# A change to a kernel

A Trainium2 kernel in raw Bass. Each change is traced through the code before it is run; then its result is given, and at the end why.

## The inputs

From the reference program:

~~~python
kernel_name = 'mk_adaln_attn_ffn_d1_seqx_r8_685fd6'
~~~

The reference program's inputs, by name, type and shape:

~~~text
x: float32 [128, 32, 256]
cond_2048: float32 [128, 256]
L0_cond_W_ih: float32 [256, 768]
L0_cond_W_hh: float32 [256, 768]
L0_cond_b_ih: float32 [768]
L0_cond_b_hh: float32 [768]
L0_attn_Wq: float32 [256, 256]
L0_attn_bq: float32 [256]
L0_attn_Wk: float32 [256, 256]
L0_attn_bk: float32 [256]
L0_attn_Wv: float32 [256, 256]
L0_attn_bv: float32 [256]
L0_attn_Wo: float32 [256, 256]
L0_attn_bo: float32 [256]
L0_cond2_coupling: float32 [256, 256]
L0_cond2_bias: float32 [256]
L0_ffn_w_gate: float32 [832, 256]
L0_ffn_w_up: float32 [832, 256]
L0_ffn_w_down: float32 [256, 832]
~~~

## The kernel

This version passes the check below. Parts that the changes do not touch are left out, as marked.

~~~python
import math
from contextlib import ExitStack
import concourse.bass as bass
from concourse import mybir
F32 = mybir.dt.float32
BF16 = mybir.dt.bfloat16
FP16 = mybir.dt.float16
F32R = mybir.dt.float32r
ALU = mybir.AluOpType
ACT = mybir.ActivationFunctionType
X = mybir.AxisListType.X
T = 32
B = 128
NI = 832
NK = 7
DT = 0.01
EPSILON = 0.08
ALPHA = 0.7
BETA = 0.8
CLAMP = 20.0
HALF = 1536.0
MAGIC = 12582912.0 + 0x6600
TINY = 1e-5
def bulk_units():
    first = [("gi", 0, m) for m in range(6)]
    at_step = []
    for t in range(T):
        n, i = divmod(t, 2)
        here = [("gi", n + 1, 3 * i + m) for m in range(3)] if n < 15 else []
        here += [("qk", n - 1, 2 * i + m) for m in range(2)] if n > 0 else []
        at_step.append(here)
    last = [("qk", 15, i) for i in range(4)]
    number = {u: i for i, u in enumerate(first + sum(at_step, []) + last)}
    return first, at_step, last, number
def build(nc, xT, condT, wih, whh, bih, bhh, wq, wk, wv, wo, bqkvo, coupT, cbias, wgT, wuT, wdT, out):
    c = DT / 2
    K1 = EPSILON * c
    A = K1 * BETA
    SH = ALPHA / BETA
    n2 = 1 - A + A * A
    n3 = 1 - 2 * A * n2
    U = 3 / K1
    kap = c * K1
    c4 = c / U
    decay = 1 - (A / 3) * (1 + 2 * (1 - A) + 2 * n2 + n3)
    p_of = (1 - A, n2, n3)
    horner = (decay / n3, n3 / (2 * n2), n2 / (1 - A), 2 * (1 - A))
    cube = (c / 3, c / 3, 2 * c / 3, c / 9)
    own = (3 + 3 / c, 3.0, 3.0, 3 + 3 / c)
    of_ps = (c4, c4, 2 * c4, c4 / 3)
    with ExitStack() as ctx:
        def sb(name, shape, dt=F32):
            return ctx.enter_context(nc.sbuf_tensor(name, shape, dt))
        def sem(name):
            return ctx.enter_context(nc.semaphore(name))
        PS = ctx.enter_context(nc.psum_tensor("PS", [128, 8, 512], F32))
        x_s = sb("x_s", [128, 2, T * B])
# ... lines 58 to 69 left out
        ident = sb("ident", [128, 128])
# ... lines 71 to 73 left out
        wmean = sb("wmean", [128, 4])
# ... lines 75 to 78 left out
        two = lambda a: a.rearrange("p (m n) -> p m n", m=2)
        raw = lambda a: a.bitcast(F32R)
        flat = lambda a: a.rearrange("p k n -> p (k n)")
        cm = lambda a, m: a[:, m * 128:(m + 1) * 128]
# ... lines 83 to 102 left out
        PR, PN, PZ = PS[:, 0, 0:256], PS[:, 1, 0:256], PS[:, 2, 0:256]
# ... lines 104 to 108 left out
        PT = [big[:, 2048 + 2048 * r:4096 + 2048 * r].rearrange("p (u n) -> p u n", u=16) for r in range(2)]
# ... lines 110 to 120 left out
        areas = [h_all[:, 2240:4096], h_all[:, 5888:8192], flat(q_s[:, :, :]), big[:, :]]
        def take(n):
            if pos[0] + n > areas[0].shape[1]:
                areas.pop(0)
                pos[0] = 0
            at = pos[0]
            pos[0] += n
            return areas[0][:, at:at + n]
        coupU = halves(take(512))
        id_s2, id_z2, id_z3 = (take(128) for _ in range(3))
        qn = [take(256) for _ in range(2)]
        pn = [take(256) for _ in range(2)]
        qs = [take(256) for _ in range(3)]
        th = take(256)
        w_ = take(256)
        u_ = [take(256) for _ in range(3)]
        W_ = [take(256) for _ in range(3)]
        v1, t1, v2, t2, t3, t4, qu = (take(256) for _ in range(7))
        qf = take(256)
        ob = [take(256) for _ in range(2)]
        sg, hN = take(NI), take(NI)
        hf = take(NK * 128)
        sm_ = take(32)
        mag = take(2)
        qiT = halves(take(128).bitcast(BF16))
        hqT = take(NK * 64).bitcast(BF16).rearrange("p (k n) -> p k n", k=NK)
        bfh = lambda bank, a, n: PS[:, bank, a:a + n // 2].bitcast(FP16)
        low = lambda a: a.bitcast(FP16).rearrange("p (n two) -> p n two", two=2)[:, :, 0]
        PQ, sqP = PS[:, 0:2, 0:128], PS[:, 4, 0:256]
        pg, po, ph = PS[:, 2:4, 0:416], PS[:, 5, 0:256], bfh(7, 0, NK * 128)
        pq, px, pqi = PS[:, 6, 0:256], PS[:, 6, 0:256], bfh(6, 256, 256)
        drive = k_s[:, 0, 1792:3840].rearrange("p (r k n) -> p r k n", r=2, k=2)
        I_at = lambda t: drive[:, t // 4 % 2, :, t % 4 * B:(t % 4 + 1) * B]
        x1n = [k_s[:, 1, 1792 + 256 * r:2048 + 256 * r] for r in range(2)]
        by416 = lambda a: a.rearrange("p (s n) -> p s n", s=2)
        q_at = lambda i, a, n=1: sm_[:, 4 * (i % 4) + a:4 * (i % 4) + a + n]
        h_at = lambda i, a, n=1: sm_[:, 16 + 4 * (i % 4) + a:16 + 4 * (i % 4) + a + n]
        pk = [min(128, NI - k * 128) for k in range(NK)]
        ld_wih = [sem(f"ld_wih{i}") for i in range(3)]
        ld_x0 = [sem("ld_x0a"), sem("ld_x0b")]
# ... lines 161 to 177 left out
        s_mx, s_sm, s_sum, s_ri, s_P, s_PT, s_F, s_add = (
            sem(n) for n in ("s_mx", "s_sm", "s_sum", "s_ri", "s_P", "s_PT", "s_F", "s_add"))
        s_wz, s_abs, s_wsum, s_wmean, s_wrec, s_wup, s_wlow, s_wq, s_wd = (
            sem(n) for n in ("s_wz", "s_abs", "s_wsum", "s_wmean", "s_wrec", "s_wup", "s_wlow", "s_wq", "s_wd"))
        s_q0, s_cb, s_mag, s_cp = sem("s_q0"), sem("s_cb"), sem("s_mag"), sem("s_cp")
        s_x1t, s_x1k, s_dr = sem("s_x1t"), sem("s_x1k"), sem("s_dr")
        s_th, s_sq, s_w, s_ps, s_next, s_seed = (sem(n) for n in ("s_th", "s_sq", "s_w", "s_ps", "s_next", "s_seed"))
        s_t3, s_t4, s_p, s_q = (sem(n) for n in ("s_t3", "s_t4", "s_p", "s_q"))
        s_pu, s_W = ([sem(f"{n}{i}") for i in range(3)] for n in ("s_pu", "s_W"))
        s_v1, s_t1, s_v2, s_t2 = (sem(n) for n in ("s_v1", "s_t1", "s_v2", "s_t2"))
        s_turnq, s_turnqi, s_gate, s_up, s_turnh, s_down = (
            sem(n) for n in ("s_turnq", "s_turnqi", "s_gate", "s_up", "s_turnh", "s_down"))
        s_red, s_inv1, s_s1, s_f1, s_hN, s_mxh, s_inv2, s_s2, s_f2, s_out = (
            sem(n) for n in ("s_red", "s_inv1", "s_s1", "s_f1", "s_hN", "s_mxh", "s_inv2", "s_s2", "s_f2", "s_out"))
        s_qf, s_qiT, s_sg, s_hf, s_hqT = (sem(n) for n in ("s_qf", "s_qiT", "s_sg", "s_hf", "s_hqT"))
        s_st = [sem("s_st0"), sem("s_st1")]
        first, at_step, last, number = bulk_units()
        numbered = {n: u for u, n in number.items()}
        def slot_free(e, u):
            if number[u] >= 5:
                kind, a, b = numbered[number[u] - 5]
                if kind == "gi":
                    e.wait_ge(s_gi, 6 * a + b + 1)
                else:
                    e.wait_ge(s_qk, 4 * a + b + 1)
# ... lines 203 to 241 left out
        def tensor(pe):
# ... lines 243 to 334 left out
            def weight_sum(w):
                pe.wait_ge(s_abs, w + 1)
                pe.matmul(PS[:, 7, w:w + 1], ones[:, :], wsum[:, w:w + 1], start=True, stop=True).then_inc(s_wsum, 1)
# ... lines 338 to 353 left out
            for i in range(10):
# ... lines 355 to 359 left out
                if i >= 2:
                    if i in (5, 6, 7):
                        pe.wait_ge(s_add, 2 * (i - 2))
                        weight_sum(i - 5)
                    project(i - 2, 0)
# ... lines 365 to 368 left out
                if 1 <= i < 8:
                    feats_of(i - 1)
            def add(m, w, x):
                return pe.matmul(PS[:, m, 0:128], w, x, start=False, stop=True, skip_group_check=True)
            def coupled(slot):
                pe.wait_ge(s_th, 2 * slot + 1)
                for m in range(2):
                    add(m, coupU[:, 0, m * 128:(m + 1) * 128], cm(th, 0))
                pe.wait_ge(s_th, 2 * slot + 2)
                for m in range(2):
                    add(m, coupU[:, 1, m * 128:(m + 1) * 128], cm(th, 1)).then_inc(s_ps, 1)
            pe.wait_ge(s_cp, 4)
            for t in range(T + 3):
                rk = t < T
                if 0 <= t - 1 < T:
                    i = t - 1
                    if i:
                        pe.wait_ge(s_qiT, i)
                    if i >= 2:
                        pe.wait_ge(s_x1k, i - 1)
                    for k in range(2):
                        pe.wait_ge(s_q, 2 * i + k + 1)
                        r = pe.transpose(cm(pq, k), cm(qn[t % 2], k), ident[:, :])
                    r.then_inc(s_turnq, 1)
                if rk:
                    pe.wait_ge(s_seed, 4 * t + 1)
                    coupled(4 * t)
                if 0 <= t - 3 < T:
                    i = t - 3
                    if i:
                        pe.wait_ge(s_hqT, i)
                    pe.wait_ge(s_hf, i + 1)
                    for k in range(NK):
                        r = pe.transpose(ph[:, k * 128:(k + 1) * 128], low(hf[:, k * 128:(k + 1) * 128]), identh[:, :])
# ... lines 403 to 412 left out
                    r.then_inc(s_up, 1)
                if rk:
                    pe.wait_ge(s_seed, 4 * t + 2)
                    coupled(4 * t + 1)
                if 0 <= t - 1 < T:
                    pe.wait_ge(s_qf, t)
                    for k in range(2):
                        r = pe.transpose(cm(pqi, k), low(cm(qf, k)), identh[:, :])
                    r.then_inc(s_turnqi, 1)
                if 0 <= t - 3 < T:
                    i = t - 3
                    if i:
                        pe.wait_ge(s_out, i)
                    else:
                        pe.wait_ge(s_wd, 2)
                    pe.wait_ge(s_hqT, i + 1)
                    for k in range(NK):
                        r = pe.matmul(po, hqT[0:pk[k], k, :], wd_q[0:pk[k], k, :], start=k == 0, stop=k == NK - 1)
                    r.then_inc(s_down, 1)
                if rk:
                    pe.wait_ge(s_seed, 4 * t + 3)
                    for m in range(2):
                        add(m, id_s2, cm(qs[0], m))
                    coupled(4 * t + 2)
                if 0 <= t - 2 < T:
                    pe.wait_ge(s_qiT, min(t, T))
                    for k in range(2):
                        r = pe.transpose(cm(px, k), x_s[:, k, (t - 2) * B:(t - 1) * B], ident[:, :])
                    r.then_inc(s_x1t, 1)
                if rk:
                    pe.wait_ge(s_seed, 4 * t + 4)
                    for m in range(2):
                        add(m, id_z2, cm(qs[0], m))
                    for m in range(2):
                        add(m, id_z3, cm(qs[1], m))
                    coupled(4 * t + 3)
                if 0 <= t - 1 < T:
                    i = t - 1
                    if i:
                        pe.wait_ge(s_hN, 2 * i)
                    else:
                        pe.wait_ge(s_wq, 1)
                    pe.wait_ge(s_qiT, i + 1)
                    for g in range(2):
                        for k in range(2):
# ... lines 458 to 460 left out
        def scalar(ac):
            def gi_out(u):
                kind, n, m = u
                if n == 0 and m == 0:
                    ac.wait_ge(s_bg, 2)
                ac.wait_ge(s_bulk, number[u] + 1)
                ac.activation(gi[:, n % 2, m, :], bulk_bank(u), ACT.Identity, bias=bg[:, m:m + 1]).then_inc(s_gi, 1)
            for u in first:
                gi_out(u)
# ... lines 470 to 485 left out
            def keep_values(i, hf):
                if i >= 2 and hf == 0:
                    ac.wait_ge(s_pv, i - 1)
                ac.wait_ge(s_Vp, 2 * i + hf + 1)
                ac.activation(Vs[i % 2][:, 2 * hf:2 * hf + 2, :].rearrange("p g n -> p (g n)"), PS[:, 4, :],
                              ACT.Copy).then_inc(s_V, 1)
            def keep_scores(i):
                if i:
                    ac.wait_ge(s_sm, i)
                else:
                    ac.wait_ge(s_hb, T)
                ac.wait_ge(s_S, i + 1)
                for r in quads:
                    o = ac.activation(Sc[r], banks[r, :, r], ACT.Copy, scale=0.5)
                o.then_inc(s_sc, 1)
            def keep_feats(i):
                four = lambda a, kk: a[:, kk, :].rearrange("p (g n) -> p g n", g=4)
                if 0 < i < 7:
                    ac.wait_ge(s_o, 2 * i)
                ac.wait_ge(s_pv, i + 1)
                for kk in range(2):
                    o = ac.activation(raw(four(f_hi[i], kk)), feats[:, :, kk, :], ACT.Identity,
                                      bias=ba[:, 2, kk:kk + 1])
                o.then_inc(s_fhi, 1)
            def weight_abs(w):
                ac.wait_ge(ld_wd if w == 2 else ld_w[w], 32 if w == 2 else 16)
                if w == 1:
                    ac.wait_ge(s_Vp, 8)
                if w == 2:
                    ac.wait_ge(s_wz, 1)
                    ac.wait_ge(s_Vp, 10)
                ac.activation(w_dst[w], w_src[w], ACT.Abs, accum_out=wsum[:, w:w + 1]).then_inc(s_abs, 1)
# ... lines 518 to 532 left out
            def drive_block(n, k):
                ac.activation(drive[:, n % 2, k, :], x_s[:, k, n * 512:(n + 1) * 512], ACT.Identity,
                              bias=cb[:, k:k + 1], scale=U).then_inc(s_dr, 1)
            def stage(slot):
                s = slot % 4
                src = qn[slot // 4 % 2] if s == 0 else qs[s - 1]
                for m in range(2):
                    if slot == 0:
                        ac.wait_ge(s_q0, 1)
                    elif s == 0:
                        ac.wait_ge(s_q, slot // 2 - 1 + m)
                    else:
                        ac.wait_ge(s_next, 2 * slot - 1 + m)
                    ac.activation(cm(th, m), cm(src, m), ACT.Tanh).then_inc(s_th, 1)
                ac.activation(sqP, src, ACT.Square, scale=math.sqrt(cube[s])).then_inc(s_sq, 1)
            ac.wait_ge(s_cb, 1)
            ac.wait_ge(s_add, 16)
            for k in range(2):
                drive_block(0, k)
            for t in range(T + 3):
                rk = t < T
                if rk:
                    stage(4 * t)
                if 0 <= t - 2 < T:
                    i = t - 2
                    ac.wait_ge(s_f1, i + 1)
                    ac.wait_ge(s_gate, i + 1)
                    ac.activation(by416(sg), pg, ACT.Silu, scale=q_at(i, 2)).then_inc(s_sg, 1)
                if rk:
                    stage(4 * t + 1)
                if 0 <= t - 1 < T:
                    i = t - 1
                    if i == 0:
                        ac.wait_ge(s_mag, 2)
                    ac.wait_ge(s_s1, i + 1)
                    ac.activation(qf, pq, ACT.Identity, scale=q_at(i, 1), bias=mag[:, 0:1]).then_inc(s_qf, 1)
                if 0 <= t - 3 < T:
                    ac.wait_ge(s_turnh, t - 2)
                    ac.activation(hqT, ph.rearrange("p (k n) -> p k n", k=NK), ACT.Copy, bias=-HALF).then_inc(s_hqT, 1)
                if rk:
                    stage(4 * t + 2)
                if 0 <= t - 1 < T:
                    ac.wait_ge(s_turnqi, t)
                    ac.activation(qiT, pqi.rearrange("p (k n) -> p k n", k=2), ACT.Copy, bias=-HALF).then_inc(s_qiT, 1)
                n, k = divmod(t + 3, 4)
                if k < 2 and n < 8:
                    if n >= 2:
                        ac.wait_ge(s_W[2], 4 * n - 4)
                    drive_block(n, k)
                if rk:
                    stage(4 * t + 3)
                if 0 <= t - 2 < T:
                    i = t - 2
                    if i >= 2:
                        ac.wait_ge(s_out, i - 1)
                    ac.wait_ge(s_x1t, i + 1)
                    ac.activation(x1n[i % 2], px, ACT.Copy).then_inc(s_x1k, 1)
                    ac.wait_ge(s_s2, i + 1)
                    ac.activation(hf[:, 0:NI], hN, ACT.Identity, scale=h_at(i, 1), bias=mag[:, 0:1]).then_inc(s_hf, 1)
        def vector(ve):
            ve.wait_ge(ld_b, 32)
            ve.tensor_tensor(bg[:, 0:4], bi[:, 0:4], bh[:, 0:4], ALU.add).then_inc(s_bg, 1)
            ve.tensor_copy(bg[:, 4:6], bi[:, 4:6]).then_inc(s_bg, 1)
            for i in range(3):
                ve.wait_ge(ld_wih[i], 16)
            ve.tensor_copy(raw(wih_hi), wih_s).then_inc(s_wih, 1)
            ve.wait_ge(ld_x0[1], 32)
            ve.tensor_copy(raw(x_hi[1]), x_s[:, :, 256:512]).then_inc(s_x1, 1)
            ve.wait_ge(s_x1, 1)
            ve.tensor_tensor(raw(x_lo[1]), x_s[:, :, 256:512], x_hi[1], ALU.subtract).then_inc(s_x1, 1)
            ve.wait_ge(s_wih, 1)
            ve.tensor_tensor(raw(wih_lo), wih_s, wih_hi, ALU.subtract).then_inc(s_wih, 1)
            ve.wait_ge(ld_wqk, 32)
            ve.tensor_copy(raw(wqk_hi), wqk_s).then_inc(s_wqk, 1)
            ve.wait_ge(s_wqk, 1)
            ve.tensor_tensor(raw(wqk_lo), wqk_s, wqk_hi, ALU.subtract).then_inc(s_wqk, 1)
            def qk_out(u):
                kind, j, i = u
                w, m = divmod(i, 2)
                dst = (q_s, k_s)[w][:, m, :].rearrange("p (b t) -> p t b", t=T)[:, 2 * j:2 * j + 2, :]
                if j == 0 and i == 0:
                    ve.wait_ge(ld_ba, 16)
                ve.wait_ge(s_bulk, number[u] + 1)
                ve.tensor_scalar(dst, bulk_bank(u).rearrange("p (t b) -> p t b", t=2), ba[:, w, m:m + 1], None,
                                 ALU.add).then_inc(s_qk, 1)
            for t in range(T):
                n, col = t // 2, t % 2 * B
# ... lines 620 to 674 left out
            def maximum(i):
                ve.wait_ge(s_sc, i + 1)
                ve.tensor_reduce(mx, Sc, X, ALU.max).then_inc(s_mx, 1)
                if i:
                    ve.wait_ge(s_e, i)
                ve.wait_ge(s_mx, i + 1)
                ve.tensor_tensor(Sm, Sc, bc(mx), ALU.subtract).then_inc(s_sm, 1)
            def normal(i):
                ve.wait_ge(s_e, i + 1)
                ve.tensor_reduce(sm, Ee, X, ALU.add).then_inc(s_sum, 1)
                ve.wait_ge(s_sum, i + 1)
                ve.reciprocal(ri, sm).then_inc(s_ri, 1)
                ve.wait_ge(s_ri, i + 1)
                ve.tensor_tensor(Pn, Ee, bc(ri), ALU.mult).then_inc(s_P, 1)
# ... lines 689 to 697 left out
            def keep_feats(i):
                four = lambda a, kk: a[:, kk, :].rearrange("p (g n) -> p g n", g=4)
                ve.wait_ge(s_fhi, i + 1)
                for kk in range(2):
                    o = ve.scalar_tensor_tensor(raw(four(f_lo[i], kk)), feats[:, :, kk, :], ba[:, 2, kk:kk + 1],
                                                four(f_hi[i], kk), ALU.add, ALU.subtract)
                o.then_inc(s_F, 1)
            def residual(i, m):
                xd = x_s[:, m, :].rearrange("p (t b) -> p t b", b=B)[:, :, 16 * i:16 * i + 16]
                ve.wait_ge(s_o, 2 * i + m + 1)
                ve.scalar_tensor_tensor(xd, PS[:, out_bank(i, m), :].rearrange("p (b t) -> p t b", t=T),
                                        ba[:, 3, m:m + 1], xd, ALU.add, ALU.add).then_inc(s_add, 1)
            def weight_mean(w):
                ve.wait_ge(s_wsum, w + 1)
                ve.tensor_scalar(wmean[:, w:w + 1], PS[:, 7, w:w + 1], 1.0 / (NI * 256), TINY, ALU.mult,
                                 ALU.max).then_inc(s_wmean, 1)
            def weight_scale(w):
                ve.wait_ge(s_wmean, w + 1)
                ve.reciprocal(wscale[:, w:w + 1], wmean[:, w:w + 1]).then_inc(s_wrec, 1)
                ve.wait_ge(s_wrec, w + 1)
                ve.tensor_scalar(w_dst[w], w_src[w], wscale[:, w:w + 1], 0.5, ALU.mult, ALU.is_gt).then_inc(s_wup, 1)
            def weight_lower(w):
                ve.wait_ge(s_wup, w + 1)
                ve.tensor_scalar(w_src[w], w_src[w], wscale[:, w:w + 1], -0.5, ALU.mult, ALU.is_lt).then_inc(s_wlow, 1)
            def weight_half(at):
                ve.wait_ge(s_wlow, 3)
                ve.tensor_tensor(w_dst[2][:, at:at + 896], w_dst[2][:, at:at + 896], w_src[2][:, at:at + 896],
                                 ALU.subtract).then_inc(s_wd, 1)
            for i in range(10):
                if i == 9:
# ... lines 728 to 730 left out
                    ve.tensor_copy(qn[0], condf)
                    ve.tensor_scalar(pn[0], condf, SH, U, ALU.subtract, ALU.mult).then_inc(s_q0, 1)
                    ve.wait_ge(ld_cb, 16)
                    ve.tensor_scalar(cb[:, :], cb[:, :], SH, U, ALU.subtract, ALU.mult).then_inc(s_cb, 1)
                if i == 8:
                    keep_feats(7)
# ... lines 737 to 761 left out
            ve.wait_ge(s_pv, 8)
            ve.memset(mag, MAGIC).then_inc(s_mag, 1)
            ve.memset(hf[:, NI:NK * 128], MAGIC).then_inc(s_mag, 1)
            def seed(slot):
                t, s = divmod(slot, 4)
                q, p = qn[t % 2], pn[t % 2]
                if s == 0:
                    if t:
                        ve.wait_ge(s_p, t)
                    else:
                        ve.wait_ge(s_add, 16)
                    ve.wait_ge(s_dr, 2 * (t // 4) + 2)
                    if t:
                        ve.wait_ge(s_next, 2 * slot)
                    ve.tensor_tensor(PQ, I_at(t), two(p), ALU.subtract).then_inc(s_seed, 1)
                else:
                    k = ((1 - kap) / c4, (1 + 2 * A * kap) / (2 * c4), -(1 + 2 * A * A * kap) / c4)[s - 1]
                    ve.wait_ge(s_W[s - 1], t + 1)
                    ve.wait_ge(s_next, 2 * slot)
                    ve.scalar_tensor_tensor(PQ, two(q), k, two(W_[s - 1]), ALU.mult, ALU.add).then_inc(s_seed, 1)
            def cubic(slot, src):
                s = slot % 4
                ve.wait_ge(s_sq, slot + 1)
                ve.scalar_tensor_tensor(w_, sqP, cube[s] * own[s], src, ALU.subtract, ALU.mult).then_inc(s_w, 1)
            def nexts(slot, dst):
                ve.wait_ge(s_w, slot + 1)
                for m in range(2):
                    ve.wait_ge(s_ps, 2 * slot + m + 1)
                    ve.scalar_tensor_tensor(cm(dst, m), PS[:, m, 0:128], of_ps[slot % 4], cm(w_, m), ALU.mult,
                                            ALU.subtract).then_inc(s_next, 1)
            for t in range(T + 3):
                q = qn[t % 2]
                rk = t < T
                if rk:
                    seed(4 * t)
                if 0 <= t - 1 < T:
                    i = t - 1
                    ve.wait_ge(s_turnq, i + 1)
                    ve.tensor_reduce(q_at(i, 0), pq, X, ALU.max, apply_absolute_value=True).then_inc(s_red, 1)
                    ve.wait_ge(s_red, i + 1)
                    ve.tensor_scalar(q_at(i, 0), q_at(i, 0), TINY, 1.0 / 127.0, ALU.max, ALU.mult).then_inc(s_inv1, 1)
                    ve.wait_ge(s_inv1, i + 1)
                    ve.reciprocal(q_at(i, 1), q_at(i, 0)).then_inc(s_s1, 1)
                    ve.tensor_scalar(q_at(i, 2, 2), wmean[:, 0:2], q_at(i, 0), None, ALU.mult).then_inc(s_f1, 1)
                if rk:
                    cubic(4 * t, q)
                    nexts(4 * t, qs[0])
                if rk:
                    seed(4 * t + 1)
                if t == 0:
                    weight_scale(2)
                if 0 <= t - 2 < T:
                    i = t - 2
                    if i:
                        ve.wait_ge(s_hf, i)
                    ve.wait_ge(s_up, i + 1)
                    for g in range(2):
                        at = slice(g * 416, (g + 1) * 416)
                        ve.scalar_tensor_tensor(hN[:, at], pg[:, g], q_at(i, 3), sg[:, at], ALU.mult,
                                                ALU.mult).then_inc(s_hN, 1)
                if rk:
                    cubic(4 * t + 1, qs[0])
                    nexts(4 * t + 1, qs[1])
                if rk:
                    seed(4 * t + 2)
                if t == 0:
                    weight_lower(2)
                if t < T - 1:
                    ve.wait_ge(s_t2, t + 1)
                    ve.scalar_tensor_tensor(t3, t2, horner[2], qs[1], ALU.mult, ALU.add).then_inc(s_t3, 1)
                if 0 <= t - 2 < T:
                    i = t - 2
                    ve.wait_ge(s_hN, 2 * i + 2)
                    ve.tensor_reduce(h_at(i, 0), hN, X, ALU.max, apply_absolute_value=True).then_inc(s_mxh, 1)
                if rk:
                    cubic(4 * t + 2, qs[1])
                    nexts(4 * t + 2, qs[2])
                if rk:
                    seed(4 * t + 3)
                if 0 <= t - 2 < T:
                    i = t - 2
                    ve.wait_ge(s_mxh, i + 1)
                    ve.tensor_scalar(h_at(i, 0), h_at(i, 0), TINY, 1.0 / 127.0, ALU.max, ALU.mult).then_inc(s_inv2, 1)
                    ve.wait_ge(s_inv2, i + 1)
                    ve.reciprocal(h_at(i, 1), h_at(i, 0)).then_inc(s_s2, 1)
                    ve.tensor_scalar(h_at(i, 2), wmean[:, 2:3], h_at(i, 0), None, ALU.mult).then_inc(s_f2, 1)
                if t == 0:
                    weight_half(0)
                if t < T - 1:
                    ve.wait_ge(s_t3, t + 1)
                    ve.wait_ge(s_next, 8 * t + 6)
                    ve.scalar_tensor_tensor(t4, t3, horner[3], qs[2], ALU.mult, ALU.add).then_inc(s_t4, 1)
                    ve.wait_ge(s_t4, t + 1)
                    ve.tensor_scalar(pn[(t + 1) % 2], t4, (CLAMP - SH) * U, (-CLAMP - SH) * U, ALU.min,
                                     ALU.max).then_inc(s_p, 1)
                if 0 <= t - 3 < T:
                    i = t - 3
                    if i >= 2:
                        ve.wait_ge(s_st[i % 2], 16 * (i // 2))
                    ve.wait_ge(s_f2, i + 1)
                    ve.wait_ge(s_x1k, i + 1)
                    ve.wait_ge(s_down, i + 1)
                    ve.scalar_tensor_tensor(ob[i % 2], po, h_at(i, 2), x1n[i % 2], ALU.mult,
                                            ALU.add).then_inc(s_out, 1)
                if rk:
                    cubic(4 * t + 3, qs[2])
                    nexts(4 * t + 3, qu)
                    for m in range(2):
                        ve.wait_ge(s_next, 8 * t + 7 + m)
                        ve.tensor_scalar(cm(qn[(t + 1) % 2], m), cm(qu, m), CLAMP, -CLAMP, ALU.min,
                                         ALU.max).then_inc(s_q, 1)
                if t == 0:
                    weight_half(896)
        def gpsimd(po_):
            po_.memset(ones[:, :], 1.0).then_inc(s_const, 1)
            po_.memset(ident[:, :], 0.0).then_inc(s_const, 1)
            po_.wait_ge(s_const, 2)
            po_.affine_select(out=ident[:, :], in_=ident[:, :], compare_op=ALU.not_equal, fill=1.0, base=0,
                              pattern=[[-1, 128]], channel_multiplier=1).then_inc(s_const, 1)
            po_.wait_ge(s_const, 3)
            po_.tensor_copy(identh[:, :], ident[:, :]).then_inc(s_const, 1)
            for t in range(T):
                n, col = t // 2, t % 2 * B
# ... lines 885 to 888 left out
                if t < T - 1:
                    po_.wait_ge(s_hi, t + 1)
                    po_.tensor_tensor(raw(lo), hn, hi, ALU.subtract).then_inc(s_hlo, 1)
                if n < 14:
                    at = (n + 2) * 256 + col
                    po_.wait_ge(s_xhi, t + 1)
                    po_.tensor_tensor(raw(x_lo[n % 2][:, :, col:col + B]), x_s[:, :, at:at + B],
                                      x_hi[n % 2][:, :, col:col + B], ALU.subtract).then_inc(s_xlo, 1)
            po_.wait_ge(s_qk, 64)
            po_.wait_ge(s_hb, T)
            for r in range(2):
                po_.memset(PT[r][:, :, :], 0.0).then_inc(s_zero, 1)
            for i in range(9):
                if i < 7:
# ... lines 903 to 906 left out
                    po_.wait_ge(s_vhi, i + 1)
                    po_.tensor_tensor(raw(lo), src, hi, ALU.subtract).then_inc(s_split, 1)
                if i == 6:
                    po_.wait_ge(s_wlow, 1)
                    po_.tensor_tensor(w_dst[0], w_dst[0], w_src[0], ALU.subtract).then_inc(s_wq, 1)
                if i == 8:
                    po_.wait_ge(ld_coup, 16)
                    po_.wait_ge(s_Vp, 16)
                    po_.tensor_scalar(coupU, coup, U, 0.0, ALU.mult, ALU.add).then_inc(s_cp, 1)
                    for dst, f in ((id_s2, -kap / c4), (id_z2, (1 + 2 * A * kap) / c4), (id_z3, (2 - 2 * kap) / c4)):
                        po_.tensor_scalar(dst, ident[:, :], f, 0.0, ALU.mult, ALU.add).then_inc(s_cp, 1)
                    po_.wait_ge(s_wlow, 2)
                    po_.tensor_tensor(w_dst[1], w_dst[1], w_src[1], ALU.subtract).then_inc(s_wq, 1)
            for t in range(T):
                q, p = qn[t % 2], pn[t % 2]
                if t:
                    po_.wait_ge(s_p, t)
                else:
                    po_.wait_ge(s_q0, 1)
                for u, done, f in zip(u_, s_pu, p_of):
                    po_.tensor_scalar(u, p, -f, 0.0, ALU.mult, ALU.add).then_inc(done, 1)
                po_.wait_ge(s_dr, 2 * (t // 4) + 2)
                for u, W, have, done in zip(u_, W_, s_pu, s_W):
                    po_.wait_ge(have, t + 1)
                    po_.tensor_tensor(two(W), two(u), I_at(t), ALU.add).then_inc(done, 1)
                if t < T - 1:
                    po_.tensor_scalar(v1, p, horner[0], 0.0, ALU.mult, ALU.add).then_inc(s_v1, 1)
                    if t:
                        po_.wait_ge(s_q, 2 * t)
                    po_.wait_ge(s_v1, t + 1)
                    po_.tensor_tensor(t1, v1, q, ALU.add).then_inc(s_t1, 1)
                    po_.wait_ge(s_t1, t + 1)
                    po_.tensor_scalar(v2, t1, horner[1], 0.0, ALU.mult, ALU.add).then_inc(s_v2, 1)
                    po_.wait_ge(s_v2, t + 1)
                    po_.wait_ge(s_next, 8 * t + 2)
                    po_.tensor_tensor(t2, v2, qs[0], ALU.add).then_inc(s_t2, 1)
        block = ctx.enter_context(nc.Block())
        block.tensor(tensor)
        block.scalar(scalar)
# ... lines 946 to 948 left out
def kernel(x, cond_2048, L0_cond_W_ih, L0_cond_W_hh, L0_cond_b_ih, L0_cond_b_hh, L0_attn_Wq, L0_attn_bq,
# ... lines 950 to 955 left out
    def cols(b):
        return np.asarray(b).reshape(-1, 128).T
# ... lines 958 to 970 left out
    args = [nc.dram_tensor(k, v.shape, mb.dt.from_np(v.dtype), kind="ExternalInput").ap() for k, v in arrays.items()]
    out = nc.dram_tensor("out", (128, 32, 256), mb.dt.float32, kind="ExternalOutput").ap()
# ... lines 973 to 976 left out
~~~

## The check

Each version is built for the chip and then run in the instruction-level simulator with its race detector on. The run must end, and the outputs must be finite and agree with the reference within bounds. A version can fail by a data race, a semaphore race, a deadlock, NaN or inf, wrong values, a read of memory that it has not written, or a refusal by the build. The simulator fills memory that was never written with NaN and refuses most reads of bytes that still belong to an earlier tile.

## Change 1, to the kernel above

~~~diff
--- before.py
+++ after.py
@@ -127,20 +127,19 @@
             pos[0] += n
             return areas[0][:, at:at + n]
         coupU = halves(take(512))
-        id_s2, id_z2, id_z3 = (take(128) for _ in range(3))
+        id_q1, id_s2, id_z3 = (take(128) for _ in range(3))
         qn = [take(256) for _ in range(2)]
         pn = [take(256) for _ in range(2)]
         qs = [take(256) for _ in range(3)]
         th = take(256)
         w_ = take(256)
-        u_ = [take(256) for _ in range(3)]
-        W_ = [take(256) for _ in range(3)]
-        v1, t1, v2, t2, t3, t4, qu = (take(256) for _ in range(7))
+        u3, uz, W3, WZ, dq, t1, t2, t3, t4 = (take(256) for _ in range(9))
         qf = take(256)
         ob = [take(256) for _ in range(2)]
         sg, hN = take(NI), take(NI)
         hf = take(NK * 128)
-        sm_ = take(32)
+        sm_ = take(64)
+        wvec = take(8)
         mag = take(2)
         qiT = halves(take(128).bitcast(BF16))
         hqT = take(NK * 64).bitcast(BF16).rearrange("p (k n) -> p k n", k=NK)
@@ -148,13 +147,14 @@
         low = lambda a: a.bitcast(FP16).rearrange("p (n two) -> p n two", two=2)[:, :, 0]
         PQ, sqP = PS[:, 0:2, 0:128], PS[:, 4, 0:256]
         pg, po, ph = PS[:, 2:4, 0:416], PS[:, 5, 0:256], bfh(7, 0, NK * 128)
-        pq, px, pqi = PS[:, 6, 0:256], PS[:, 6, 0:256], bfh(6, 256, 256)
+        pq, px, pqi = PS[:, 6, 0:256], PS[:, 5, 256:512], bfh(6, 256, 256)
         drive = k_s[:, 0, 1792:3840].rearrange("p (r k n) -> p r k n", r=2, k=2)
         I_at = lambda t: drive[:, t // 4 % 2, :, t % 4 * B:(t % 4 + 1) * B]
         x1n = [k_s[:, 1, 1792 + 256 * r:2048 + 256 * r] for r in range(2)]
         by416 = lambda a: a.rearrange("p (s n) -> p s n", s=2)
-        q_at = lambda i, a, n=1: sm_[:, 4 * (i % 4) + a:4 * (i % 4) + a + n]
-        h_at = lambda i, a, n=1: sm_[:, 16 + 4 * (i % 4) + a:16 + 4 * (i % 4) + a + n]
+        q_at = lambda i, a, n=1: sm_[:, 8 * (i % 4) + a:8 * (i % 4) + a + n]
+        h_at = lambda i, a, n=1: sm_[:, 32 + 8 * (i % 4) + a:32 + 8 * (i % 4) + a + n]
+        wide = lambda a, n: a.broadcast_to([128, n])
         pk = [min(128, NI - k * 128) for k in range(NK)]
         ld_wih = [sem(f"ld_wih{i}") for i in range(3)]
         ld_x0 = [sem("ld_x0a"), sem("ld_x0b")]
@@ -183,12 +183,12 @@
         s_x1t, s_x1k, s_dr = sem("s_x1t"), sem("s_x1k"), sem("s_dr")
         s_th, s_sq, s_w, s_ps, s_next, s_seed = (sem(n) for n in ("s_th", "s_sq", "s_w", "s_ps", "s_next", "s_seed"))
         s_t3, s_t4, s_p, s_q = (sem(n) for n in ("s_t3", "s_t4", "s_p", "s_q"))
-        s_pu, s_W = ([sem(f"{n}{i}") for i in range(3)] for n in ("s_pu", "s_W"))
-        s_v1, s_t1, s_v2, s_t2 = (sem(n) for n in ("s_v1", "s_t1", "s_v2", "s_t2"))
+        s_u3, s_uz, s_W3, s_WZ, s_dq, s_t1, s_t2 = (
+            sem(n) for n in ("s_u3", "s_uz", "s_W3", "s_WZ", "s_dq", "s_t1", "s_t2"))
         s_turnq, s_turnqi, s_gate, s_up, s_turnh, s_down = (
             sem(n) for n in ("s_turnq", "s_turnqi", "s_gate", "s_up", "s_turnh", "s_down"))
-        s_red, s_inv1, s_s1, s_f1, s_hN, s_mxh, s_inv2, s_s2, s_f2, s_out = (
-            sem(n) for n in ("s_red", "s_inv1", "s_s1", "s_f1", "s_hN", "s_mxh", "s_inv2", "s_s2", "s_f2", "s_out"))
+        s_red, s_tq, s_s1, s_hN, s_mxh, s_thh, s_s2, s_osc, s_out, s_wvec = (
+            sem(n) for n in ("s_red", "s_tq", "s_s1", "s_hN", "s_mxh", "s_thh", "s_s2", "s_osc", "s_out", "s_wvec"))
         s_qf, s_qiT, s_sg, s_hf, s_hqT = (sem(n) for n in ("s_qf", "s_qiT", "s_sg", "s_hf", "s_hqT"))
         s_st = [sem("s_st0"), sem("s_st1")]
         first, at_step, last, number = bulk_units()
@@ -378,14 +378,12 @@
                 for m in range(2):
                     add(m, coupU[:, 1, m * 128:(m + 1) * 128], cm(th, 1)).then_inc(s_ps, 1)
             pe.wait_ge(s_cp, 4)
-            for t in range(T + 3):
+            for t in range(T + 4):
                 rk = t < T
                 if 0 <= t - 1 < T:
                     i = t - 1
                     if i:
                         pe.wait_ge(s_qiT, i)
-                    if i >= 2:
-                        pe.wait_ge(s_x1k, i - 1)
                     for k in range(2):
                         pe.wait_ge(s_q, 2 * i + k + 1)
                         r = pe.transpose(cm(pq, k), cm(qn[t % 2], k), ident[:, :])
@@ -413,6 +411,8 @@
                     r.then_inc(s_up, 1)
                 if rk:
                     pe.wait_ge(s_seed, 4 * t + 2)
+                    for m in range(2):
+                        add(m, id_q1, cm(qn[t % 2], m))
                     coupled(4 * t + 1)
                 if 0 <= t - 1 < T:
                     pe.wait_ge(s_qf, t)
@@ -422,7 +422,8 @@
                 if 0 <= t - 3 < T:
                     i = t - 3
                     if i:
-                        pe.wait_ge(s_out, i)
+                        pe.wait_ge(s_osc, i)
+                        pe.wait_ge(s_x1k, i)
                     else:
                         pe.wait_ge(s_wd, 2)
                     pe.wait_ge(s_hqT, i + 1)
@@ -435,14 +436,18 @@
                         add(m, id_s2, cm(qs[0], m))
                     coupled(4 * t + 2)
                 if 0 <= t - 2 < T:
-                    pe.wait_ge(s_qiT, min(t, T))
+                    i = t - 2
+                    if i == 0:
+                        pe.wait_ge(s_add, 16)
+                    else:
+                        pe.wait_ge(s_x1k, i)
+                    if i >= 2:
+                        pe.wait_ge(s_osc, i - 1)
                     for k in range(2):
-                        r = pe.transpose(cm(px, k), x_s[:, k, (t - 2) * B:(t - 1) * B], ident[:, :])
+                        r = pe.transpose(cm(px, k), x_s[:, k, i * B:(i + 1) * B], ident[:, :])
                     r.then_inc(s_x1t, 1)
                 if rk:
                     pe.wait_ge(s_seed, 4 * t + 4)
-                    for m in range(2):
-                        add(m, id_z2, cm(qs[0], m))
                     for m in range(2):
                         add(m, id_z3, cm(qs[1], m))
                     coupled(4 * t + 3)
@@ -549,15 +554,22 @@
             ac.wait_ge(s_add, 16)
             for k in range(2):
                 drive_block(0, k)
-            for t in range(T + 3):
+            for t in range(T + 4):
                 rk = t < T
                 if rk:
                     stage(4 * t)
                 if 0 <= t - 2 < T:
                     i = t - 2
-                    ac.wait_ge(s_f1, i + 1)
+                    ac.wait_ge(s_tq, i + 1)
                     ac.wait_ge(s_gate, i + 1)
                     ac.activation(by416(sg), pg, ACT.Silu, scale=q_at(i, 2)).then_inc(s_sg, 1)
+                if 0 <= t - 4 < T:
+                    i = t - 4
+                    if i >= 2:
+                        ac.wait_ge(s_st[i % 2], 16 * (i // 2))
+                    ac.wait_ge(s_down, i + 1)
+                    ac.wait_ge(s_x1t, min(i + 2, T))
+                    ac.activation(ob[i % 2], po, ACT.Copy, scale=h_at(i, 2)).then_inc(s_osc, 1)
                 if rk:
                     stage(4 * t + 1)
                 if 0 <= t - 1 < T:
@@ -565,7 +577,7 @@
                     if i == 0:
                         ac.wait_ge(s_mag, 2)
                     ac.wait_ge(s_s1, i + 1)
-                    ac.activation(qf, pq, ACT.Identity, scale=q_at(i, 1), bias=mag[:, 0:1]).then_inc(s_qf, 1)
+                    ac.activation(qf, pq, ACT.Identity, scale=q_at(i, 4), bias=mag[:, 0:1]).then_inc(s_qf, 1)
                 if 0 <= t - 3 < T:
                     ac.wait_ge(s_turnh, t - 2)
                     ac.activation(hqT, ph.rearrange("p (k n) -> p k n", k=NK), ACT.Copy, bias=-HALF).then_inc(s_hqT, 1)
@@ -574,21 +586,25 @@
                 if 0 <= t - 1 < T:
                     ac.wait_ge(s_turnqi, t)
                     ac.activation(qiT, pqi.rearrange("p (k n) -> p k n", k=2), ACT.Copy, bias=-HALF).then_inc(s_qiT, 1)
+                if 0 <= t - 3 < T:
+                    i = t - 3
+                    if i >= 2:
+                        ac.wait_ge(s_out, i - 1)
+                    ac.wait_ge(s_x1t, i + 1)
+                    ac.wait_ge(s_down, i + 1)
+                    ac.activation(x1n[i % 2], px, ACT.Copy).then_inc(s_x1k, 1)
                 n, k = divmod(t + 3, 4)
                 if k < 2 and n < 8:
                     if n >= 2:
-                        ac.wait_ge(s_W[2], 4 * n - 4)
+                        ac.wait_ge(s_seed, 16 * (n - 1) - 3)
+                        ac.wait_ge(s_WZ, 4 * n - 4)
                     drive_block(n, k)
                 if rk:
                     stage(4 * t + 3)
                 if 0 <= t - 2 < T:
                     i = t - 2
-                    if i >= 2:
-                        ac.wait_ge(s_out, i - 1)
-                    ac.wait_ge(s_x1t, i + 1)
-                    ac.activation(x1n[i % 2], px, ACT.Copy).then_inc(s_x1k, 1)
                     ac.wait_ge(s_s2, i + 1)
-                    ac.activation(hf[:, 0:NI], hN, ACT.Identity, scale=h_at(i, 1), bias=mag[:, 0:1]).then_inc(s_hf, 1)
+                    ac.activation(hf[:, 0:NI], hN, ACT.Identity, scale=h_at(i, 4), bias=mag[:, 0:1]).then_inc(s_hf, 1)
         def vector(ve):
             ve.wait_ge(ld_b, 32)
             ve.tensor_tensor(bg[:, 0:4], bi[:, 0:4], bh[:, 0:4], ALU.add).then_inc(s_bg, 1)
@@ -762,23 +778,32 @@
             ve.wait_ge(s_pv, 8)
             ve.memset(mag, MAGIC).then_inc(s_mag, 1)
             ve.memset(hf[:, NI:NK * 128], MAGIC).then_inc(s_mag, 1)
-            def seed(slot):
-                t, s = divmod(slot, 4)
-                q, p = qn[t % 2], pn[t % 2]
-                if s == 0:
-                    if t:
-                        ve.wait_ge(s_p, t)
-                    else:
-                        ve.wait_ge(s_add, 16)
-                    ve.wait_ge(s_dr, 2 * (t // 4) + 2)
-                    if t:
-                        ve.wait_ge(s_next, 2 * slot)
-                    ve.tensor_tensor(PQ, I_at(t), two(p), ALU.subtract).then_inc(s_seed, 1)
+            ve.wait_ge(s_wmean, 3)
+            ve.memset(wvec, 1.0 / 127.0).then_inc(s_wvec, 1)
+            ve.wait_ge(s_wvec, 1)
+            ve.tensor_scalar(wvec[:, 1:3], wmean[:, 0:2], 1.0 / 127.0, None, ALU.mult).then_inc(s_wvec, 1)
+            ve.tensor_scalar(wvec[:, 4:5], wmean[:, 2:3], 1.0 / 127.0, None, ALU.mult).then_inc(s_wvec, 1)
+            def seed_1(t):
+                if t:
+                    ve.wait_ge(s_p, t)
+                    ve.wait_ge(s_next, 8 * t)
                 else:
-                    k = ((1 - kap) / c4, (1 + 2 * A * kap) / (2 * c4), -(1 + 2 * A * A * kap) / c4)[s - 1]
-                    ve.wait_ge(s_W[s - 1], t + 1)
-                    ve.wait_ge(s_next, 2 * slot)
-                    ve.scalar_tensor_tensor(PQ, two(q), k, two(W_[s - 1]), ALU.mult, ALU.add).then_inc(s_seed, 1)
+                    ve.wait_ge(s_add, 16)
+                ve.wait_ge(s_dr, 2 * (t // 4) + 2)
+                ve.tensor_tensor(PQ, I_at(t), two(pn[t % 2]), ALU.subtract).then_inc(s_seed, 1)
+            def seed_2(t):
+                ve.wait_ge(s_next, 8 * t + 2)
+                ve.scalar_tensor_tensor(PQ, two(pn[t % 2]), -(1 - A), I_at(t), ALU.mult, ALU.add).then_inc(s_seed, 1)
+            def seed_3(t):
+                ve.wait_ge(s_W3, t + 1)
+                ve.wait_ge(s_next, 8 * t + 4)
+                ve.scalar_tensor_tensor(PQ, two(qn[t % 2]), (1 + 2 * A * kap) / (2 * c4), two(W3), ALU.mult,
+                                        ALU.add).then_inc(s_seed, 1)
+            def seed_4(t):
+                ve.wait_ge(s_dq, t + 1)
+                ve.wait_ge(s_WZ, t + 1)
+                ve.wait_ge(s_next, 8 * t + 6)
+                ve.scalar_tensor_tensor(PQ, two(dq), 1 / c4, two(WZ), ALU.mult, ALU.add).then_inc(s_seed, 1)
             def cubic(slot, src):
                 s = slot % 4
                 ve.wait_ge(s_sq, slot + 1)
@@ -787,27 +812,38 @@
                 ve.wait_ge(s_w, slot + 1)
                 for m in range(2):
                     ve.wait_ge(s_ps, 2 * slot + m + 1)
-                    ve.scalar_tensor_tensor(cm(dst, m), PS[:, m, 0:128], of_ps[slot % 4], cm(w_, m), ALU.mult,
+                    ve.scalar_tensor_tensor(dst(m), PS[:, m, 0:128], of_ps[slot % 4], cm(w_, m), ALU.mult,
                                             ALU.subtract).then_inc(s_next, 1)
-            for t in range(T + 3):
+            for t in range(T + 4):
                 q = qn[t % 2]
                 rk = t < T
                 if rk:
-                    seed(4 * t)
+                    seed_1(t)
+                if t < T - 1:
+                    if t:
+                        ve.wait_ge(s_q, 2 * t)
+                    else:
+                        ve.wait_ge(s_q0, 1)
+                    ve.scalar_tensor_tensor(t1, pn[t % 2], horner[0], q, ALU.mult, ALU.add).then_inc(s_t1, 1)
                 if 0 <= t - 1 < T:
                     i = t - 1
                     ve.wait_ge(s_turnq, i + 1)
                     ve.tensor_reduce(q_at(i, 0), pq, X, ALU.max, apply_absolute_value=True).then_inc(s_red, 1)
-                    ve.wait_ge(s_red, i + 1)
-                    ve.tensor_scalar(q_at(i, 0), q_at(i, 0), TINY, 1.0 / 127.0, ALU.max, ALU.mult).then_inc(s_inv1, 1)
-                    ve.wait_ge(s_inv1, i + 1)
-                    ve.reciprocal(q_at(i, 1), q_at(i, 0)).then_inc(s_s1, 1)
-                    ve.tensor_scalar(q_at(i, 2, 2), wmean[:, 0:2], q_at(i, 0), None, ALU.mult).then_inc(s_f1, 1)
                 if rk:
                     cubic(4 * t, q)
-                    nexts(4 * t, qs[0])
-                if rk:
-                    seed(4 * t + 1)
+                if 0 <= t - 1 < T:
+                    ve.wait_ge(s_red, t)
+                    if t == 1:
+                        ve.wait_ge(s_wvec, 3)
+                    ve.scalar_tensor_tensor(q_at(i, 1, 3), wide(q_at(i, 0), 3), TINY, wvec[:, 0:3], ALU.max,
+                                            ALU.mult).then_inc(s_tq, 1)
+                if rk:
+                    nexts(4 * t, lambda m: cm(qs[0], m))
+                if 0 <= t - 1 < T:
+                    ve.wait_ge(s_tq, t)
+                    ve.reciprocal(q_at(t - 1, 4), q_at(t - 1, 1)).then_inc(s_s1, 1)
+                if rk:
+                    seed_2(t)
                 if t == 0:
                     weight_scale(2)
                 if 0 <= t - 2 < T:
@@ -821,54 +857,50 @@
                                                 ALU.mult).then_inc(s_hN, 1)
                 if rk:
                     cubic(4 * t + 1, qs[0])
-                    nexts(4 * t + 1, qs[1])
-                if rk:
-                    seed(4 * t + 2)
+                    nexts(4 * t + 1, lambda m: cm(qs[1], m))
+                if t < T - 1:
+                    ve.wait_ge(s_t1, t + 1)
+                    ve.wait_ge(s_next, 8 * t + 2)
+                    ve.scalar_tensor_tensor(t2, t1, horner[1], qs[0], ALU.mult, ALU.add).then_inc(s_t2, 1)
+                if rk:
+                    seed_3(t)
                 if t == 0:
                     weight_lower(2)
-                if t < T - 1:
-                    ve.wait_ge(s_t2, t + 1)
-                    ve.scalar_tensor_tensor(t3, t2, horner[2], qs[1], ALU.mult, ALU.add).then_inc(s_t3, 1)
                 if 0 <= t - 2 < T:
                     i = t - 2
                     ve.wait_ge(s_hN, 2 * i + 2)
                     ve.tensor_reduce(h_at(i, 0), hN, X, ALU.max, apply_absolute_value=True).then_inc(s_mxh, 1)
                 if rk:
                     cubic(4 * t + 2, qs[1])
-                    nexts(4 * t + 2, qs[2])
-                if rk:
-                    seed(4 * t + 3)
                 if 0 <= t - 2 < T:
-                    i = t - 2
                     ve.wait_ge(s_mxh, i + 1)
-                    ve.tensor_scalar(h_at(i, 0), h_at(i, 0), TINY, 1.0 / 127.0, ALU.max, ALU.mult).then_inc(s_inv2, 1)
-                    ve.wait_ge(s_inv2, i + 1)
-                    ve.reciprocal(h_at(i, 1), h_at(i, 0)).then_inc(s_s2, 1)
-                    ve.tensor_scalar(h_at(i, 2), wmean[:, 2:3], h_at(i, 0), None, ALU.mult).then_inc(s_f2, 1)
+                    ve.scalar_tensor_tensor(h_at(i, 1, 2), wide(h_at(i, 0), 2), TINY, wvec[:, 3:5], ALU.max,
+                                            ALU.mult).then_inc(s_thh, 1)
+                if rk:
+                    nexts(4 * t + 2, lambda m: cm(qs[2], m))
+                if 0 <= t - 2 < T:
+                    ve.wait_ge(s_thh, i + 1)
+                    ve.reciprocal(h_at(i, 4), h_at(i, 1)).then_inc(s_s2, 1)
+                if rk:
+                    seed_4(t)
                 if t == 0:
                     weight_half(0)
                 if t < T - 1:
+                    ve.wait_ge(s_t2, t + 1)
+                    ve.wait_ge(s_next, 8 * t + 4)
+                    ve.scalar_tensor_tensor(t3, t2, horner[2], qs[1], ALU.mult, ALU.add).then_inc(s_t3, 1)
                     ve.wait_ge(s_t3, t + 1)
                     ve.wait_ge(s_next, 8 * t + 6)
                     ve.scalar_tensor_tensor(t4, t3, horner[3], qs[2], ALU.mult, ALU.add).then_inc(s_t4, 1)
                     ve.wait_ge(s_t4, t + 1)
                     ve.tensor_scalar(pn[(t + 1) % 2], t4, (CLAMP - SH) * U, (-CLAMP - SH) * U, ALU.min,
                                      ALU.max).then_inc(s_p, 1)
-                if 0 <= t - 3 < T:
-                    i = t - 3
-                    if i >= 2:
-                        ve.wait_ge(s_st[i % 2], 16 * (i // 2))
-                    ve.wait_ge(s_f2, i + 1)
-                    ve.wait_ge(s_x1k, i + 1)
-                    ve.wait_ge(s_down, i + 1)
-                    ve.scalar_tensor_tensor(ob[i % 2], po, h_at(i, 2), x1n[i % 2], ALU.mult,
-                                            ALU.add).then_inc(s_out, 1)
                 if rk:
                     cubic(4 * t + 3, qs[2])
-                    nexts(4 * t + 3, qu)
+                    nexts(4 * t + 3, lambda m: PS[:, m, 128:256])
                     for m in range(2):
                         ve.wait_ge(s_next, 8 * t + 7 + m)
-                        ve.tensor_scalar(cm(qn[(t + 1) % 2], m), cm(qu, m), CLAMP, -CLAMP, ALU.min,
+                        ve.tensor_scalar(cm(qn[(t + 1) % 2], m), PS[:, m, 128:256], CLAMP, -CLAMP, ALU.min,
                                          ALU.max).then_inc(s_q, 1)
                 if t == 0:
                     weight_half(896)
@@ -913,33 +945,33 @@
                     po_.wait_ge(ld_coup, 16)
                     po_.wait_ge(s_Vp, 16)
                     po_.tensor_scalar(coupU, coup, U, 0.0, ALU.mult, ALU.add).then_inc(s_cp, 1)
-                    for dst, f in ((id_s2, -kap / c4), (id_z2, (1 + 2 * A * kap) / c4), (id_z3, (2 - 2 * kap) / c4)):
+                    for dst, f in ((id_q1, (1 - kap) / c4), (id_s2, -kap / c4), (id_z3, (2 - 2 * kap) / c4)):
                         po_.tensor_scalar(dst, ident[:, :], f, 0.0, ALU.mult, ALU.add).then_inc(s_cp, 1)
                     po_.wait_ge(s_wlow, 2)
                     po_.tensor_tensor(w_dst[1], w_dst[1], w_src[1], ALU.subtract).then_inc(s_wq, 1)
-            for t in range(T):
-                q, p = qn[t % 2], pn[t % 2]
-                if t:
-                    po_.wait_ge(s_p, t)
-                else:
-                    po_.wait_ge(s_q0, 1)
-                for u, done, f in zip(u_, s_pu, p_of):
-                    po_.tensor_scalar(u, p, -f, 0.0, ALU.mult, ALU.add).then_inc(done, 1)
-                po_.wait_ge(s_dr, 2 * (t // 4) + 2)
-                for u, W, have, done in zip(u_, W_, s_pu, s_W):
-                    po_.wait_ge(have, t + 1)
-                    po_.tensor_tensor(two(W), two(u), I_at(t), ALU.add).then_inc(done, 1)
-                if t < T - 1:
-                    po_.tensor_scalar(v1, p, horner[0], 0.0, ALU.mult, ALU.add).then_inc(s_v1, 1)
+            for t in range(T + 4):
+                p = pn[t % 2]
+                if t < T:
                     if t:
-                        po_.wait_ge(s_q, 2 * t)
-                    po_.wait_ge(s_v1, t + 1)
-                    po_.tensor_tensor(t1, v1, q, ALU.add).then_inc(s_t1, 1)
-                    po_.wait_ge(s_t1, t + 1)
-                    po_.tensor_scalar(v2, t1, horner[1], 0.0, ALU.mult, ALU.add).then_inc(s_v2, 1)
-                    po_.wait_ge(s_v2, t + 1)
-                    po_.wait_ge(s_next, 8 * t + 2)
-                    po_.tensor_tensor(t2, v2, qs[0], ALU.add).then_inc(s_t2, 1)
+                        po_.wait_ge(s_p, t)
+                    else:
+                        po_.wait_ge(s_q0, 1)
+                    po_.tensor_scalar(u3, p, -n2, 0.0, ALU.mult, ALU.add).then_inc(s_u3, 1)
+                    po_.wait_ge(s_t1 if t < T - 1 else s_seed, t + 1 if t < T - 1 else 4 * t + 1)
+                    po_.wait_ge(s_dr, 2 * (t // 4) + 2)
+                    po_.wait_ge(s_u3, t + 1)
+                    po_.tensor_tensor(two(W3), two(u3), I_at(t), ALU.add).then_inc(s_W3, 1)
+                    po_.tensor_scalar(uz, p, -n3, 0.0, ALU.mult, ALU.add).then_inc(s_uz, 1)
+                    po_.wait_ge(s_seed, 4 * t + 2)
+                    po_.wait_ge(s_uz, t + 1)
+                    po_.tensor_tensor(two(WZ), two(uz), I_at(t), ALU.add).then_inc(s_WZ, 1)
+                    po_.tensor_tensor(dq, qs[0], qn[t % 2], ALU.subtract).then_inc(s_dq, 1)
+                    po_.wait_ge(s_seed, 4 * t + 3)
+                if 0 <= t - 4 < T:
+                    i = t - 4
+                    po_.wait_ge(s_x1k, i + 1)
+                    po_.wait_ge(s_osc, i + 1)
+                    po_.tensor_tensor(ob[i % 2], ob[i % 2], x1n[i % 2], ALU.add).then_inc(s_out, 1)
         block = ctx.enter_context(nc.Block())
         block.tensor(tensor)
         block.scalar(scalar)
~~~

### Trace

1. The diff, in order.
- Takes: `id_q1` replaces `id_z2`; u_/W_/v1/v2/qu become `u3, uz, W3, WZ, dq`; `sm_` is 64 wide; `wvec` is new.
- `px` moves from bank 6 to bank 5, columns 256:512. `q_at`/`h_at` get stride 8, and `wide` appears.
- Semaphores are renamed; s_osc, s_tq, s_thh, s_wvec and s_dq are new.
- PE: T+4 trips, an `id_q1` add in slot 1, new bank 5 waits, `id_z2` dropped.
- ACT: po is scaled into `ob`, the px copy moves, drive_block waits differ.
- DVE: wvec setup, seeds split, t1/t2 taken over, scales fused, slot 3 result goes to `PS[:, m, 128:256]`.
- Pool: W3, WZ, dq and the final add into `ob`.

2. Placement. Area 0 holds 1856: 512+384+512+256=1664, so pn[1] opens area 1, as before. There qs, th, w_ end at 1536, and u3, uz, W3 end at exactly 2304. Before, u_ filled the same 768 words. Area 2 (q_s, 8192) now begins with WZ and hqT ends at 5514, against 6498 before. The first writes there (mag, hf tail, wvec) follow `ve.wait_ge(s_pv, 8)`. WZ and dq follow `s_seed >= 2`, t1 is on DVE later. u3's first write waits s_q0 at the address that u_[0] had under the same wait. No new area is touched.

3. Bank 5: can PE write while ACT reads, or px be lost? At trip t, down(i=t-3) waits `s_osc >= t-3` and `s_x1k >= t-3`: all earlier po and px reads are complete. ACT copies px(t-3) after `s_down >= t-2`, so after that matmul group. PE then transposes px(t-2) after `s_x1k >= t-2` and `s_osc >= t-3`. At trip t+1 ACT reads po(t-3) after `s_down >= t-2` and `s_x1t >= t-1`, and down(t-2) waits `s_osc >= t-2`. Every PE/ACT pair alternates. A start flag in this bank clears bits but not data, as the Trainium skill's PSUM page states, so px(t-3) survives down(t-3) and po survives the transpose. No px transpose sits inside the po group. First trip t=2: px(0) waits `s_add >= 16`, after DVE's residual reads.

4. Does this waiting close a cycle? Trip 3: down(0) needs s_hqT 1, which ACT gives before the px copy. ACT's px(0) waits s_down 1, and PE reaches it before coupled(14) and px(1). ACT has done stage(14) earlier in its trip. Middle trip 10: ACT osc(6) needs s_down 7 and s_x1t 8, both from PE trip 9. Last: PE trip 34 down(31) needs s_osc 31, from ACT trip 34's osc(30), which needs s_x1t min(32,32)=32 from PE trip 33. ACT trip 35 osc(31) needs s_down 32. Pool trip 35 adds ob for 31. The extra trip is exactly what is used.

5. ob and x1n. osc(i) waits `s_st[i%2] >= 16*(i//2)`: i=2 and i=3 each wait for one store on their semaphore. Pool adds after s_x1k and s_osc at i+1, then s_out. x1n(i) is rewritten after `s_out >= i-1`, which covers i-2. The sync code that stores ob is left out; s_out keeps its count per output.

6. Banks 0 and 1. Slot 3's `nexts` reads PS 0:128, writes 128:256 in fp32, with one PSUM tensor input and w_ from SBUF, legal for VectorE. The clamp waits `8*t + 7 + m` for its own half. Could PE's next write to bank 1 meet the clamp's read? At trip t+1, PE first transposes qn after `s_q >= 2t+2`, both clamps, before any `add`. Closed there. PQ's columns 0:128 are the accumulated ones as before, so the written-bits position is unchanged.

7. id_q1 reads qn[t%2]: PE waited s_q 2t at the trip's head; for t=0 it waited s_th, fed by s_q0. Overwriting occurs on DVE in trip t+1 after that trip's s_ps, later than PE's read. The s_cp total remains 1+3=4.

8. Pool buffers. W3(t) is written after s_t1; seed_3(t-1), its reader, was waited by `s_seed >= 4(t-1)+3`. WZ and dq for t+1 follow s_p t+1 and seed 4t+6, both after seed_4(t) on the in-order DVE. dq's inputs: seed_2 waited `s_next >= 8t+2`, so qs[0] is there. qs[0] is next overwritten after seed_4 waited s_dq. u3 and uz have their RAW waits. pn(t-1) readers end before s_WZ, which seed_4(t-1) waits, before pn is overwritten. For t=31 the substitute wait is s_seed 125, seed_1's count.

9. Drive ring. Block n needs I_at(4n-5) to have been read. `s_seed >= 16n-19` is seed_1's count only, while seed_2 is 16n-18: a suspicion of a missing reader. But `s_WZ >= 4n-4` is for t=4n-5, and Pool issued that WZ after `s_seed >= 4t+2`. The off-by-one is harmless. For n=2, t=3: WZ 4 follows s_seed 14.

10. Horner. t1 = p*h0+q, t2 = t1*h1+qs[0], same formula. Their RAW waits are s_t1, s_t2, s_t3, s_t4, with s_next 8t+2, 8t+4, 8t+6. At t=0, t1 waits s_q0.

11. Values of the seeds. seed_2 plus id_q1 equals the old -(1-A)p+I+q(1-kap)/c4. seed_3 is unchanged. seed_4 uses (qs0-q)/c4 where the factors were (1+2A·kap) and (1+2A²·kap). With c=0.005, K1=4e-4, A=3.2e-4, kap=2e-6, 2A·kap is 1.3e-9, below fp32 rounding. No wrong value here.

12. Scales. `q_at(i,1,3)` = max(red, TINY)*wvec[0:3] gives s, s·wmean0, s·wmean1; index 4 is 1/s. h: wvec[3:5] = 1/127 and wmean2/127; index 1, 2, then 4 the reciprocal. All fit in stride 8, and readers use 2, 3, 4 correctly. wvec 0 and 3 come from memset, with s_wvec 1 waited before the column writes and 3 waited at t=1. `s_wmean >= 3` before the loop can be met: base weight_scale(2) at t=0 needs it with no weight_mean printed in between.

13. Waits for scales: Silu has s_tq; hN's q_at(i,3) was waited by DVE at trip t-1; hf has s_s2; osc's h_at(i,2) follows ACT's s_s2 wait at trip i+2, itself after s_thh. The variable i in the two later t-2 blocks is still t-2. Slots of four are rewritten two trips after osc.

14. Bank 6 keeps pq and pqi: qf waits s_s1 after the reduction, pqi waits s_qf, the next pq waits s_qiT. Dropping s_x1k there is right, since px left.

15. Operand legality: Copy with a [128,1] scale is an ordinary ACTIVATE scale; the Trainium skill's ScalarE page allows pointer scale. `broadcast_to` as a source with step 0 does not overlap its output. Builder handling of both cannot be proved from printed lines, a small remaining risk.

16. Weighing: no fault found. The riskiest new access is ACT's late read of po in bank 5 beside px, closed by `ac.wait_ge(s_x1t, min(i + 2, T))` with PE's `pe.wait_ge(s_osc, i)`. The forecast is a pass.

Verdict before the run: it passes the check (chance of passing: 88 in 100).

### Result

The version passed the check. It also gave the right result on a Trainium2 chip.

## Why change 1 passed

A near version failed with a data race:

~~~text
PsumBankConflict: PSUM bank conflict (core 0): Activation READ(PS) and the earlier PE WRITE(PS) both use PSUM bank 5, partitions 0-31, and nothing orders them: the earlier instruction is PE instruction #3461 and engine Activation is only synchronized with PE instructions through #3459.
Prior Instruction I-4763 :  PE Matmult out=[dt.float32@PS_set+2944:[[4096, 128], [1, 128]]] in=[dt.float32@ident_set:[[128, 128], [1, 128]], dt.float32@x_s_set+8064:[[8192, 128], [1, 128]]] start_tensor_calc=True stop_tensor_calc=True is_transpose=True tile_size=(128, 128) tile_position=(0, 0)  update:S[s_x1t]++1
[cut]
~~~

From that version to this one:

~~~diff
--- before.py
+++ after.py
@@ -442,4 +442,6 @@
                     else:
                         pe.wait_ge(s_x1k, i)
+                    if i >= 2:
+                        pe.wait_ge(s_osc, i - 1)
                     for k in range(2):
                         r = pe.transpose(cm(px, k), x_s[:, k, i * B:(i + 1) * B], ident[:, :])
@@ -567,4 +569,5 @@
                         ac.wait_ge(s_st[i % 2], 16 * (i // 2))
                     ac.wait_ge(s_down, i + 1)
+                    ac.wait_ge(s_x1t, min(i + 2, T))
                     ac.activation(ob[i % 2], po, ACT.Copy, scale=h_at(i, 2)).then_inc(s_osc, 1)
                 if rk:
~~~

The weak place is PSUM bank 5, which now holds `po` and `px` together. ACT's scaled copy of `po` for item i runs at trip i+4, after PE has issued the `px` transpose of item i+1 at trip i+3. `ac.wait_ge(s_down, i + 1)` covers only the matmuls in front of that transpose; `ac.wait_ge(s_x1t, min(i + 2, T))` covers the transpose.

The near version lacked that wait. Its message shows a write to `PS` at +2944 from `x_s` at +8064. 8064 = 4096 + 31·128, so it is the k=1 transpose of item 31 at PE trip 33. The reader is likely the `po` copy of item 30 at ACT trip 34: #3459 fits the last matmul of down(30), and #3461 the second transpose after it.

Earlier trips were covered by other waits: `stage` up to trip 31, `s_gate` for the Silu at trips 32 and 33. Trip 34 has neither. The other added wait, `pe.wait_ge(s_osc, i - 1)`, repeats what down(i-1) already waited for in the same PE trip.

The rule is in the message and in the PSUM page: two engines on one bank and quadrant must be ordered, even at disjoint columns.

The trace in hindsight. The forecast was right. Steps 3 and 4 decided it, and step 16 names the very line that the near version lacked. The recounts hold: 5514 and 6498 words in area 2, `s_x1t` 8 at trip 10 and 32 for item 30, `s_seed` 16n-19 against seed_2's 16n-18, 2A·kap near 1.3e-9. Step 3 did not notice that PE's `s_osc` wait before the transpose is redundant. The result settles step 15's doubt about `broadcast_to` and the pointer scale on Copy, and step 12's `s_wmean` count, which leaned on left-out lines. Step 5 left the store code open; the pass covers it.

To carry over. When two results come to share a PSUM bank, check each reader against the other result's latest write to that bank, and repeat the check in the drain trips, where the main loop's incidental waits have ended.
